# A change to a kernel

A Trainium2 kernel in raw Bass. Each change is traced through the code before it is run; then its result is given, and at the end why.

## The inputs

From the reference program:

~~~python
kernel_name = 'mk_sandwich_d1_jaxref_r8_70da3d'
~~~

The reference program's inputs, by name, type and shape:

~~~text
L0_attn_x: float32 [4, 512, 256]
L0_attn_Wqkv: float32 [256, 768]
L0_attn_Wlr: float32 [256, 12]
L0_attn_Wm: float32 [256, 4]
L0_attn_bm: float32 [4]
L0_attn_Ws: float32 [256, 4]
L0_attn_bs: float32 [4]
L0_attn_Wo: float32 [256, 256]
L0_attn_w0: float32 [4, 64, 64]
L0_attn_w1: float32 [4, 64, 64]
L0_attn_w2: float32 [4, 64, 64]
L0_attn_o_norm_g: float32 [64]
L0_attn_qk_scale: float32 [256, 2]
L0_attn_qk_offset: float32 [256, 2]
L0_ffn_proj1: float32 [1024, 256]
L0_ffn_proj1_bias: float32 [1024]
L0_ffn_proj2: float32 [256, 1024]
L0_ffn_proj2_bias: float32 [256]
L0_ffn_gate_w: float32 [256, 8]
~~~

## The kernel

This version passes the check below. Parts that the changes do not touch are left out, as marked.

~~~python
from contextlib import ExitStack
import numpy as np
import concourse.bass as bass
from concourse import mybir
F32 = mybir.dt.float32
ALU = mybir.AluOpType
ACT = mybir.ActivationFunctionType
AX = mybir.AxisListType
P = 128
BATCH, SEQ, DIM = 4, 512, 256
CHUNK = 128
CHUNKS = SEQ // CHUNK
HD = 64
NH = DIM // HD
KC = DIM // P
# ... lines 16 to 39 left out
RAISED_AHEAD = dict(
    tensor=("ct_ps", "dh_ps", "dw_ps", "f2_ps", "fw_ps", "gba_ps", "mm_ps", "nt_ps", "out_ps", "pt_ps", "s_ps", "tr_ps", "v_ps",
            "xT_ps", "x_ps"),
    scalar=("A", "W1D", "WT", "XT", "att_T", "cT", "dh", "h", "lr_log", "one_t", "pT", "qk_raw", "xn2T", "xnT"),
    vector=("B", "X", "comb", "dgba", "dsig", "el", "f2", "fw_silu", "gT", "lr", "masked", "mm", "mom", "ms", "psum_r", "silu",
            "ss", "ssq", "ttt_T", "v_raw", "wo_n", "yg"),
# ... lines 46 to 48 left out
RISES = dict(
    ln1_stats=1, ln1_mv=1, ln1_var=1, ln1_rstd=1, xn=1, xT_ps=2, xnT=2,
    lr_neg=1, lr_exp=1, lr_log=1, lr=1, ms_tanh=1, ms=1, mm_ps=1, mm=1, decayed=3,
    qk_ps=4, qk_raw=4, v_ps=4, v_raw=4, sig=4, silu=4, sq=4, ssq=4, nq=4, nq_eps=4, rq=4, qn=4, klv=4,
    tr_ps=10, att_T=4, ttt_T=6,
    gba_ps=2, gba_tanh=2, dh_ps=1, dh=1, sg=2, el=2, one_t=2, dhbm=2, dsig=2, dgba=2, dw_ps=3,
    fw_ps=2, fw_tanh=2, fw_silu=2, gT=2, out_ps=2, out_sq=1, out_ms=1, out_var=1, out_rs=1, out_f=1, y=1, yg=1,
    mom=3, mom_sq=3, mom_ss=3, ss_ps=3, ss=3, fro=3, fro_eps=3, rfro=3, x0=3,
    xt_ps=15, XT=15, a_ps=15, A=15, b_ps=15, B=15, x_ps=15, X=15, V=3,
    u_sq=3, u_ss=3, u_n=3, u_eps=3, u_r=3, u_f=3, W=3, w_ps=3, WT=3, W1D=1,
    s_ps=4, masked=4, neg_max=4, prob=4, psum_r=4, pt_ps=4, pT=4, pv_ps=4, comb=4, ct_ps=4, cT=4,
    k_prev=1, v_prev=1, m_prev=1,
    wo_ps=4, wo_st=4, wo_mv=4, wo_var=4, wo_rstd=4, wo_n=4, x1=4,
    l2_st=4, l2_mv=4, l2_var=4, l2_rstd=4, xn2=4, nt_ps=4, xn2T=4, f1_ps=8, h=8,
    f2_ps=4, f2=4, f2_st=4, f2_mv=4, f2_var=4, f2_rstd=4, f2_n=4, outb=4,
# ... lines 64 to 68 left out
FIRST = steps("""
    XT LN1 QK.0 LNX ZS VV.0 SI.0 MT.0 WI QK.1 VV.1 NQ.0 QK.2 SI.1 VV.2 QK.3 SI.2 VV.3 SM NQ.1 SP NQ.2 NR.0 WX.0 SI.3
# ... lines 71 to 73 left out
BODY = steps("""
    GB.0 LN1 FE.0 FW.0 EL.0 DH GB.1 LNX FW.1 S.0 XT FE.1 ELB.0 EL.1 DW.0 S.1 ELB.1 OUT.0 OUT.1 DW.1 OE MU.0 MU.1 S.2
# ... lines 76 to 91 left out
WORK_BANKS = {"XT": 2, "MM": 1, "QK": 1, "VV": 1, "TR": 1, "S": 1, "PT": 1, "PV": 1, "CT": 1, "WO": 1, "NT": 1,
              "F1": 1, "F2": 1, "MT": 1}
UPDATE_BANKS = ("SS", "TX", "NB", "NX", "WX")
UPD0, UPD1, GRAM0, GRAM1 = 4, 5, 6, 7
def bank_plan(steps):
    plan, held, turn, upd_turn = {}, set(), 0, 0
    for step in steps:
# ... lines 99 to 118 left out
        elif kind in UPDATE_BANKS:
            plan[step] = [UPD0 + upd_turn % 2]
            upd_turn += 1
    return plan
def layer_kernel(nc, x, Wqkv, Wlr, Wm, bm, Ws, bs, Wo, w0, w1, w2, o_norm_g, qk_scale, qk_offset,
                 proj1, proj1_bias, proj2, proj2_bias, out):
    with ExitStack() as ctx:
# ... lines 126 to 170 left out
        xnT = sb("xnT", KC, BATCH * P)
# ... lines 172 to 178 left out
        mm = sb("mm", 8)
# ... lines 180 to 193 left out
        WT02 = sb("WT02", BATCH, 2, 2, 2, HD)
        W1T = sb("W1T", BATCH, 2, 2, HD)
        W1D = sb("W1D", BATCH, 2, 2, HD)
# ... lines 197 to 203 left out
        ss = sb("ss", 3, 8)
# ... lines 205 to 207 left out
        X = sb("X", 3, 8, HD)
        XT = sb("XT", 3, 8, HD)
        A = sb("A", 3, 8, HD)
        B = sb("B", 3, 8, HD)
# ... lines 212 to 216 left out
        masked = sb("masked", 2, 2, 2 * P)
# ... lines 218 to 221 left out
        pT = sb("pT", 2, 2, 2, P)
# ... lines 223 to 232 left out
        xn2T = sb("xn2T", KC, BATCH * P)
# ... lines 234 to 241 left out
        w_in = share(X, 0, 3, 2, HD)
        sg, dhbm = share(X, 0, 2, 8, HD), share(XT, 512, 2, 8, HD)
        gT = share(pT, 0, 2, 4, P)
        hidden = (share(A, 1024, 8, HD), share(X, 1024, 8, HD))
        sq = share(y, 0, 2, 2 * DIM)
        cT = share(aqT, 0, 2, KC, P)
        dh = share(A, 0, 2, 2, 2, 2, HD)
        fw_t = share(B, 0, 2, 512)
        fw_s = fw_t
        out_sq = share(B, 0, 2, 8, HD)
        m_sq, u_sq, U, V = XT, B, A, decayed
        rows_a = sb("rows_a", BATCH, DIM)
        wo_n = f2 = f2_n = outb = rows_a
        rows_b = sb("rows_b", BATCH, DIM)
        xn = xn2 = comb = rows_b
        prob = masked
        qn = silu
        raised_ahead = {name for names in RAISED_AHEAD.values() for name in names}
        S = {name: Signal(sem("s_" + name), n, int(name in raised_ahead)) for name, n in RISES.items()}
# ... lines 261 to 267 left out
        def wait_apart(eng, *waits):
            waits = [(sem_, n if isinstance(n, int) else eng.to_reg(n)) for sem_, n in filter(None, waits)]
            eng.wait_ge(consts, 1)
            for sem_, n in waits:
                eng.wait_ge(sem_, n)
# ... lines 273 to 278 left out
        def _(sp):
            for name in RAISED_AHEAD["sync"]:
                sp.sem_inc(S[name].sem)
            sp.dma_start(x_in[:, :, :], rows(0)).then_inc(S["x_in"].sem, 16)
            sp.dma_start(wqkv[:, :, 0:3 * DIM], Wqkv.rearrange("(k p) n -> p k n", p=P)).then_inc(ld_qkv, 16)
            sp.dma_start(wsmall[:, :, 0:12], Wlr.rearrange("(k p) n -> p k n", p=P)).then_inc(ld_small, 16)
            sp.dma_start(wsmall[:, :, 12:16], Wm.rearrange("(k p) n -> p k n", p=P)).then_inc(ld_small, 16)
            sp.dma_start(wsmall[:, :, 16:20], Ws.rearrange("(k p) n -> p k n", p=P)).then_inc(ld_small, 16)
            sp.dma_start(small_bias[:, 12:16], bm.partition_broadcast(P)).then_inc(ld_misc, 16)
            sp.dma_start(small_bias[:, 16:20], bs.partition_broadcast(P)).then_inc(ld_misc, 16)
            sp.dma_start(g_raw[:, :], o_norm_g.partition_broadcast(P)).then_inc(ld_misc, 16)
            sp.dma_start(b2[:, :], proj2_bias.partition_broadcast(P)).then_inc(ld_misc, 16)
            sp.dma_start(qk_sc[:, :, :], qk_scale.rearrange("(k p) n -> p k n", p=P)).then_inc(ld_misc, 16)
            sp.dma_start(qk_of[:, :, :], qk_offset.rearrange("(k p) n -> p k n", p=P)).then_inc(ld_misc, 16)
            sp.dma_start(b1[:, :], proj1_bias.rearrange("(k p) -> p k", p=P), allow_slow_non_contiguous=True).then_inc(ld_misc, 16)
            sp.wait_ge(ld_qkv, 16)
            for n, w in enumerate((w1, w2, w0)):
                for i in range(2):
                    sp.dma_start(w_in[64 * i:64 * i + 64, n, :, :], w[2 * i:2 * i + 2, :, :].rearrange("j r d -> r j d"))\
                        .then_inc(ld_w, 16)
            sp.dma_start(p1_raw[:, :, :], proj1.rearrange("(n p) e -> p n e", p=P)).then_inc(ld_p1, 16)
            sp.dma_start(p2_raw[:, :, :], proj2.rearrange("(k p) n -> p k n", p=P)).then_inc(ld_p2, 16)
            sp.dma_start(wo[:, :, :], Wo.rearrange("(k p) n -> p k n", p=P)).then_inc(ld_wo, 16)
            sp.dma_start(x1[:, :, :], rows(0)).then_inc(S["x_again"].sem, 16)
            def stores(c):
                for b in range(BATCH):
                    sp.wait_ge(*S["outb"](c, b + 1))
                    sp.dma_start(out[b, bass.ts(c, CHUNK), :], outb[:, b, :]).then_inc(S["stored"].sem, 16)
            def rows_in(c):
                sp.wait_ge(*S["xn"](c - 1, 1))
                sp.dma_start(x_in[:, :, :], rows(c)).then_inc(S["x_in"].sem, 16)
# ... lines 310 to 316 stand in the diff
            stores(CHUNKS - 2)
            rows_again(CHUNKS - 1)
            stores(CHUNKS - 1)
            sp.wait_ge(*S["stored"](CHUNKS, 0))
        @block.tensor
        def _(pe):
            for name in RAISED_AHEAD["tensor"]:
                pe.sem_inc(S[name].sem)
            owner = {}
            def free(bank, signal, c, n, covered_by=()):
                last = owner.get(bank)
                owner[bank] = (signal, c, n)
                return None if last is None or last[0] in covered_by else S[last[0]](*last[1:])
            def take(bank, signal, c, n, covered_by=()):
                last = free(bank, signal, c, n, covered_by)
# ... lines 332 to 344 stand in the diff
                    ps = take(bank[k], "xnT", c, k + 1)
                    for b in range(BATCH):
                        mm_ = pe.transpose(ps[:, b * P:(b + 1) * P], xn[:, b, k * P:(k + 1) * P], ident[:, :])
                    mm_.then_inc(S["xT_ps"].sem, 1)
            def MM(bank, c):
                ps = BANK[bank[0]]
                wait_apart(pe, free(bank[0], "mm", c, 1), S["ms"](c, 1))
                for i in range(2):
                    mm_ = pe.matmul(ps[64 * i:64 * i + 64, 0:8], ones_avg[:, :],
                                    ms[:, :, 2 * i:2 * i + 2], start=True, stop=True)
                mm_.then_inc(S["mm_ps"].sem, 1)
            def QK(bank, c, b):
                pe.wait_ge(ld_qkv, 16)
                ps = take(bank[0], "qk_raw", c, b + 1)
                pe.wait_ge(*S["xnT"](c, 2))
                for k in range(KC):
                    mm_ = pe.matmul(ps, xnT[:, k, b * P:(b + 1) * P], wqkv[:, k, 0:512], start=(k == 0), stop=(k == KC - 1))
                mm_.then_inc(S["qk_ps"].sem, 1)
            def VV(bank, c, b):
                pe.wait_ge(ld_small, 48)
                ps = take(bank[0], "v_raw", c, b + 1)
                for k in range(KC):
                    mm_ = pe.matmul(ps[:, 0:DIM + SMALL], xnT[:, k, b * P:(b + 1) * P], wqkv[:, k, 512:],
                                    start=(k == 0), stop=(k == KC - 1))
                mm_.then_inc(S["v_ps"].sem, 1)
            def TR(bank, c, u):
                if u < 4:
                    ps = take(bank[0], "att_T", c, u + 1)
                    pe.wait_ge(*S["qk_raw"](c, 4))
                else:
                    ps = take(bank[0], "ttt_T", c, u - 3)
                    pe.wait_ge(*S["qn"](c, 4))
                for b in range(BATCH):
                    if u < 4:
                        src = raw[:, b, u * P:(u + 1) * P]
                    elif u < 8:
                        src = qn[:, b, (u - 4) * P:(u - 3) * P]
                    else:
                        src = silu[:, b, 512 + (u - 8) * P:512 + (u - 7) * P]
# ... lines 384 to 390 stand in the diff
                        mm_ = pe.matmul(BANK[2 * bp + y_][:, j * 256:(j + 1) * 256], tttT[:, 1, j, b, :], WT02[:, b, j, :, :, :],
# ... lines 392 to 398 stand in the diff
                        mm_ = pe.matmul(BANK[GRAM0 + b // 2][:, at:at + P], tttT[:, 2, j, b, :], W1D[:, b, j, :, :],
# ... lines 400 to 406 stand in the diff
                            b = 2 * bp + y_
                            at = (y_ * 2 + j) * P
                            mm_ = pe.matmul(ps[:, at:at + P], WT02[:, b, j, kind, :, :], tttT[:, 0, j, b, :],
                                            start=True, stop=True)
                mm_.then_inc(S["fw_ps"].sem, 1)
            def OUT(c, bp):
                if bp == 0:
                    wait_apart(pe, free(2, "yg", c, 1), free(3, "yg", c, 1), S["gT"](c, 1))
                else:
                    wait_apart(pe, S["gT"](c, 2))
                for y_ in range(2):
                    for j in range(2):
                        b = 2 * bp + y_
                        at = (y_ * 2 + j) * P
                        mm_ = pe.matmul(BANK[2 + bp][:, at:at + P], gT[:, bp, 2 * y_ + j, :], W1T[:, b, j, :, :],
                                        start=True, stop=True)
                mm_.then_inc(S["out_ps"].sem, 1)
            def DW(c, bp):
                for g, bank, left, right, ready in ((G_W1, GRAM0, vl1, hidden, "el"), (G_W2, GRAM1, dhbm, kl2, "dhbm"),
                                                    (G_W0, 0, dgba, kl0, "dgba")):
                    wait_apart(pe, free(bank, "mom", c, g + 1) if bp == 0 else None, S[ready](c, bp + 1))
                    for y_ in range(2):
                        b = 2 * bp + y_
                        for j in range(2):
                            for i in range(2):
                                hd = 2 * i + j
# ... lines 433 to 438 left out
            def SS(bank, c, g):
                ps = take(bank[0], "ss", c, g + 1)
                pe.wait_ge(*S["mom_ss"](c, g + 1))
                pe.matmul(ps[:, 0:8], ones_blk[:, :], m_ss[:, g, :], start=True, stop=True).then_inc(S["ss_ps"].sem, 1)
            def TX(bank, c, it, g):
                ps = take(bank[0], "XT", c, 3 * it + g + 1, ("X",) if it else ())
                if it == 0:
                    pe.wait_ge(*S["x0"](c, g + 1))
                else:
                    pe.wait_ge(*S["X"](c, 3 * (it - 1) + g + 1))
                for b in range(BATCH):
                    mm_ = pe.transpose(ps[:, b * P:(b + 1) * P], X[:, g, 2 * b:2 * b + 2, :], ident[:, :])
                mm_.then_inc(S["xt_ps"].sem, 1)
            def NA(c, it, g):
                wait_apart(pe, free(GRAM0, "A", c, 3 * it + g + 1, ("mom", "A")), free(GRAM1, "A", c, 3 * it + g + 1),
                           S["XT"](c, 3 * it + g + 1))
                for b in range(BATCH):
                    for i, j in ((0, 0), (1, 1), (0, 1), (1, 0)):
                        half_ = XT[64 * j:64 * j + 64, g, 2 * b + i, :]
                        mm_ = pe.matmul(BANK[GRAM0 + j][64 * i:64 * i + 64, b * HD:(b + 1) * HD], half_, half_,
                                        start=True, stop=True)
                mm_.then_inc(S["a_ps"].sem, 1)
            def NB(bank, c, it, g):
                ps = BANK[bank[0]]
                wait_apart(pe, free(bank[0], "B", c, 3 * it + g + 1), S["A"](c, 3 * it + g + 1))
                for slot in range(8):
                    for i in range(2):
                        a = A[64 * i:64 * i + 64, g, slot, :]
                        mm_ = pe.matmul(ps[64 * i:64 * i + 64, slot * HD:(slot + 1) * HD], a, a, start=True, stop=True)
                mm_.then_inc(S["b_ps"].sem, 1)
            def NX(bank, c, it, g):
                ps = BANK[bank[0]]
                wait_apart(pe, free(bank[0], "X", c, 3 * it + g + 1, ("B",)), S["B"](c, 3 * it + g + 1))
                for slot in range(8):
                    for i in range(2):
                        mm_ = pe.matmul(ps[64 * i:64 * i + 64, slot * HD:(slot + 1) * HD], B[64 * i:64 * i + 64, g, slot, :],
                                        X[64 * i:64 * i + 64, g, slot, :], start=True, stop=True)
                mm_.then_inc(S["x_ps"].sem, 1)
            def WX(bank, c, g):
                ps = take(bank[0], "WT", c, g + 1)
                pe.wait_ge(*S["W"](c, g + 1))
                for b in range(BATCH):
                    mm_ = pe.transpose(ps[:, b * P:(b + 1) * P], W[:, g, 2 * b:2 * b + 2, :], ident[:, :])
                mm_.then_inc(S["w_ps"].sem, 1)
# ... lines 483 to 489 stand in the diff
                    mm_ = pe.matmul(ps[:, hd * 256:(hd + 1) * 256], aqT[:, hd, b, :], akT[:, hd, b, :, :], start=True, stop=True)
                mm_.then_inc(S["s_ps"].sem, 1)
            def PT(bank, c, b):
                ps = take(bank[0], "pT", c, b + 1)
                pe.wait_ge(*S["prob"](c, b + 1))
                for n in range(4):
                    mm_ = pe.transpose(ps[:, n * P:(n + 1) * P], prob[:, b % 2, n // 2, (n % 2) * P:(n % 2 + 1) * P], ident[:, :])
                mm_.then_inc(S["pt_ps"].sem, 1)
            def PV(bank, c, b):
                ps = take(bank[0], "comb", c, b + 1, ("pT",))
                if b == 0:
                    pe.wait_ge(*S["v_prev"](c, 0))
                    pe.wait_ge(state_zeroed, 1)
                pe.wait_ge(*S["pT"](c, b + 1))
                for hd in range(NAH):
                    for n in range(2):
                        val = v_prev[:, b, hd * P:(hd + 1) * P] if n == 0 else raw[:, b, 512 + hd * P:512 + (hd + 1) * P]
                        mm_ = pe.matmul(ps[:, hd * P:(hd + 1) * P], pT[:, b % 2, hd, n, :], val, start=(n == 0), stop=(n == 1))
                mm_.then_inc(S["pv_ps"].sem, 1)
            def CT(bank, c, b):
                ps = take(bank[0], "cT", c, b + 1, ("comb",))
                pe.wait_ge(*S["comb"](c, b + 1))
                for k in range(KC):
                    mm_ = pe.transpose(ps[:, k * P:(k + 1) * P], comb[:, b, k * P:(k + 1) * P], ident[:, :])
                mm_.then_inc(S["ct_ps"].sem, 1)
            def WO(bank, c, b):
                pe.wait_ge(ld_wo, 16)
                ps = take(bank[0], "wo_n", c, b + 1, ("cT",))
                pe.wait_ge(*S["cT"](c, b + 1))
                for k in range(KC):
                    mm_ = pe.matmul(ps[:, 0:DIM], cT[:, b % 2, k, :], wo[:, k, :], start=(k == 0), stop=(k == KC - 1))
                mm_.then_inc(S["wo_ps"].sem, 1)
            def NT(bank, c, b):
                ps = take(bank[0], "xn2T", c, b + 1)
                pe.wait_ge(*S["xn2"](c, b + 1))
                for k in range(KC):
                    mm_ = pe.transpose(ps[:, k * P:(k + 1) * P], xn2[:, b, k * P:(k + 1) * P], ident[:, :])
                mm_.then_inc(S["nt_ps"].sem, 1)
            def MT(bank, c, n):
                ps = take(bank[0], "mlp_T", c, n + 1)
                pe.wait_ge(ld_p1 if n < 4 else ld_p2, 16)
                for q in range(4):
                    if n < 4:
                        blk = p1_raw[:, 4 * (n % 2) + q, (n // 2) * P:(n // 2 + 1) * P]
                    else:
                        col = (2 * (n - 4) + q // 2) * P
                        blk = p2_raw[:, q % 2, col:col + P]
                    mm_ = pe.transpose(ps[:, q * P:(q + 1) * P], blk, ident[:, :])
                mm_.then_inc(S["mt_ps"].sem, 1)
            def F1(bank, c, n, part=None):
                at, k_th = (slice(0, 512), n + 1) if part is None else (slice(256 * part, 256 * part + 256), HC * part + n + 1)
                ps = take(bank[0], "h", c, k_th, ("xn2T",) if n == 0 else ())
                if n == 0:
                    pe.wait_ge(*S["xn2T"](c, 2 if part == 0 else 4))
                for k in range(KC):
# ... lines 545 to 552 stand in the diff
                for n in range(HC):
                    mm_ = pe.matmul(ps[:, 0:DIM], h[:, n, b * P:(b + 1) * P], p2T[:, n, :], start=(n == 0), stop=(n == HC - 1))
                mm_.then_inc(S["f2_ps"].sem, 1)
            of_next = {"XT": XT_, "MM": MM, "QK": QK, "VV": VV, "TR": TR, "WX": WX, "MT": MT}
            of_this = {"GB": GB, "DH": DH, "FW": FW, "OUT": OUT, "DW": DW, "SS": SS, "TX": TX, "NA": NA, "NB": NB, "NX": NX,
                       "S": SC, "PT": PT, "PV": PV, "CT": CT, "WO": WO, "NT": NT, "F1": F1, "F2": F2}
            def run(steps, c):
                plan = bank_plan(steps)
                for step in steps:
                    kind, *arg = step
                    bank = [plan[step]] if step in plan else []
                    if kind in of_next:
                        of_next[kind](*bank, c + 1, *arg)
                    elif kind in of_this:
                        of_this[kind](*bank, c, *arg)
# ... lines 568 to 577 stand in the diff
            for name in RAISED_AHEAD["scalar"]:
                act.sem_inc(S[name].sem)
            def copy(dst, src):
                return act.activation(dst, src, ACT.Copy)
            def XT_(bank, c):
                for k in range(KC):
                    act.wait_ge(*S["xT_ps"](c, k + 1))
                    if k == 0:
                        act.wait_ge(*S["v_ps"](c, 0))
                    copy(xnT[:, k, :], BANK[bank[k]]).then_inc(S["xnT"].sem, 1)
            def SP(c):
                act.preload_act_table_set("natural_log_exp_and_others")
                act.wait_ge(*S["lr_neg"](c, 1))
                act.activation(lr_exp[:, :, :], lr_neg[:, :, :], ACT.Exp).then_inc(S["lr_exp"].sem, 1)
                act.wait_ge(*S["lr_exp"](c, 1))
                act.activation(lr_log[:, :, :], lr_exp[:, :, :], ACT.Ln, bias=1.0).then_inc(S["lr_log"].sem, 1)
            def MS(c):
                act.preload_act_table_set("gelu_and_others")
                act.wait_ge(*S["v_raw"](c, 4))
                act.activation(ms_t[:, :, :], small[:, :, 12:20], ACT.Tanh, scale=0.5).then_inc(S["ms_tanh"].sem, 1)
            def QK(bank, c, b):
                act.wait_ge(*S["qk_ps"](c, b + 1))
                act.wait_ge(*S["tr_ps"](c, 0))
                act.wait_ge(*S["silu"](c, 0))
                copy(raw[:, b, 0:512], BANK[bank[0]]).then_inc(S["qk_raw"].sem, 1)
            def SI(c, b):
                act.wait_ge(*S["v_raw"](c, b + 1))
                act.wait_ge(*S["qk_raw"](c, b + 1))
# ... lines 606 to 611 left out
            def SQ(c, b):
# ... lines 613 to 615 left out
                if b == 0:
                    act.wait_ge(*S["comb"](c, 0))
                act.activation(sq[:, b % 2, :], silu[:, b, 0:512], ACT.Square).then_inc(S["sq"].sem, 1)
            def TR(bank, c, u):
# ... lines 620 to 631 left out
                act.activation(dst, ps.rearrange("p (b t) -> p b t", b=BATCH), ACT.Identity,
                               bias=qk_of[:, hd, kind:kind + 1], scale=qk_sc[:, hd, kind:kind + 1]).then_inc(S["att_T"].sem, 1)
# ... lines 634 to 642 left out
            def DH(c):
                act.wait_ge(*S["dh_ps"](c, 1))
                act.wait_ge(*S["dhbm"](c, 0))
                for bp in range(2):
                    for j in range(2):
                        last = copy(dh[:, bp, :, :, j, :], gram[:, bp, :].rearrange("p (y j r d) -> p y j r d", y=2, j=2, r=2)[:, :, j, :, :])
                last.then_inc(S["dh"].sem, 1)
# ... lines 650 to 658 left out
            def MU(c, g):
                act.wait_ge(*S["mom"](c, g + 1))
                act.activation(m_sq[:, g, :, :], M[:, g, :, :], ACT.Square).then_inc(S["mom_sq"].sem, 1)
            def TX(bank, c, it, g):
                act.wait_ge(*S["xt_ps"](c, 3 * it + g + 1))
                copy(XT[:, g, :, :], BANK[bank[0]].rearrange("p (s d) -> p s d", d=HD)).then_inc(S["XT"].sem, 1)
            def NA(c, it, g):
                act.wait_ge(*S["a_ps"](c, 3 * it + g + 1))
                if it:
                    act.wait_ge(*S["B"](c, 3 * (it - 1) + g + 1))
                copy(A[:, g, :, :].rearrange("p (b j) d -> p j b d", j=2),
                     gram[:, :, 0:256].rearrange("p j (b d) -> p j b d", d=HD)).then_inc(S["A"].sem, 1)
            def RN(c, g):
                act.wait_ge(*S["X"](c, 3 * (NIT - 1) + g + 1))
                act.activation(u_sq[:, g, :, :], U[:, g, :, :], ACT.Square).then_inc(S["u_sq"].sem, 1)
            def WX(bank, c, g):
# ... lines 675 to 686 left out
                last.then_inc(S["WT"].sem, 1)
                if g == G_W1:
                    act.wait_ge(*S["dh_ps"](c, 0))
                    for r in range(2):
                        last = copy(W1D[64 * r:64 * r + 64, :, :, r, :],
                                    W[64 * r:64 * r + 64, G_W1, :, :].rearrange("p (b j) d -> p b j d", j=2))
                    last.then_inc(S["W1D"].sem, 1)
            def SC(c, b):
# ... lines 695 to 702 left out
                for hd in range(NAH):
                    last = act.activation(prob[:, b % 2, hd, :], masked[:, b % 2, hd, :], ACT.Exp, bias=nmax[:, b, hd:hd + 1],
                                          scale=SCALE, accum_out=psums[:, b, hd:hd + 1])
                last.then_inc(S["prob"].sem, 1)
            def PT(bank, c, b):
# ... lines 708 to 710 left out
                copy(pT[:, b % 2, :, :, :].rearrange("p h n t -> p (h n t)"), BANK[bank[0]]).then_inc(S["pT"].sem, 1)
            def CT(bank, c, b):
# ... lines 713 to 715 left out
                copy(cT[:, b % 2, :, :].rearrange("p k t -> p (k t)"), BANK[bank[0]][:, 0:256]).then_inc(S["cT"].sem, 1)
            def NT(bank, c, b):
                act.wait_ge(*S["nt_ps"](c, b + 1))
                copy(xn2T[:, :, b * P:(b + 1) * P], BANK[bank[0]][:, 0:256].rearrange("p (k t) -> p k t", k=KC))\
                    .then_inc(S["xn2T"].sem, 1)
# ... lines 721 to 726 left out
                act.wait_ge(*S["mt_ps"](c, n + 1))
                if n < 4:
                    last = copy(p1T[:, n // 2, (n % 2) * 512:(n % 2 + 1) * 512], BANK[bank[0]])
                else:
                    last = copy(p2T[:, 2 * (n - 4):2 * (n - 4) + 2, :].rearrange("p a b -> p (a b)"), BANK[bank[0]])
                last.then_inc(S["mlp_T"].sem, 1)
            def F1(bank, c, n, part=None):
                at, k_th = (slice(0, 512), n + 1) if part is None else (slice(256 * part, 256 * part + 256), HC * part + n + 1)
                act.wait_ge(*S["f1_ps"](c, k_th))
                if n == 0:
                    act.wait_ge(*S["f2_ps"](c, 0))
                act.activation(h[:, n, at], BANK[bank[0]][:, at], ACT.Gelu, bias=b1[:, n:n + 1]).then_inc(S["h"].sem, 1)
            of_next = {"XT": XT_, "SP": SP, "MS": MS, "QK": QK, "SI": SI, "NQ": SQ, "TR": TR, "WX": WX, "WI": WI, "MT": MT}
            of_this = {"GB": GB, "DH": DH, "FW": FW, "OE": OE, "MU": MU, "TX": TX, "NA": NA, "RN": RN, "S": SC, "PT": PT,
                       "CT": CT, "NT": NT, "F1": F1}
            READS = ("XT", "QK", "TR", "WX", "MT", "TX", "PT", "CT", "NT", "F1")
            def run(steps, c):
                plan = bank_plan(steps)
                for step in steps:
                    kind, *arg = step
                    bank = [plan[step]] if kind in READS else []
                    if kind in of_next:
                        of_next[kind](*bank, c + 1, *arg)
                    elif kind in of_this:
                        of_this[kind](*bank, c, *arg)
            act.preload_act_table_set("gelu_and_others")
# ... lines 753 to 759 stand in the diff
        def _(dve):
            for name in RAISED_AHEAD["vector"]:
                dve.sem_inc(S[name].sem)
            def stt(out_, in0, scalar, in1, op0, op1):
                return dve.scalar_tensor_tensor(out=out_, in0=in0, scalar=scalar, in1=in1, op0=op0, op1=op1)
            def LN1(c):
                dve.wait_ge(*S["x_in"](c, 16))
                dve.wait_ge(*S["xT_ps"](c, 0))
                for b in range(BATCH):
                    last = dve.bn_stats(st1[:, b, :], x_in[:, b, :])
                last.then_inc(S["ln1_stats"].sem, 1)
                wait_apart(dve, S["ln1_stats"](c, 1))
                for b in range(BATCH):
                    last = dve.bn_aggr(mv1[:, b, :], st1[:, b, :])
                last.then_inc(S["ln1_mv"].sem, 1)
            def LNX(c):
                dve.wait_ge(*S["ln1_rstd"](c, 1))
                for b in range(BATCH):
                    last = dve.tensor_scalar(xn[:, b, :], x_in[:, b, :], mv1[:, b, 0:1], rstd1[:, b:b + 1],
                                             ALU.subtract, ALU.mult)
                last.then_inc(S["xn"].sem, 1)
            def SM(c):
                dve.wait_ge(*S["v_raw"](c, 4))
                dve.wait_ge(*S["lr_log"](c, 0))
                z = small[:, :, 0:12]
# ... lines 785 to 795 left out
            def MM(bank, c):
                dve.wait_ge(*S["mm_ps"](c, 1))
                dve.wait_ge(*S["decayed"](c, 0))
                dve.tensor_copy(mm[:, :], BANK[bank[0]][:, 0:8]).then_inc(S["mm"].sem, 1)
            def VV(bank, c, b):
# ... lines 801 to 807 left out
                dve.tensor_tensor(small[:, b, :], BANK[bank[0]][:, DIM:DIM + SMALL], small_bias[:, :], ALU.add)\
                    .then_inc(S["v_raw"].sem, 1)
# ... lines 810 to 819 left out
            def NQ(c, b):
                dve.wait_ge(*S["sq"](c, b + 1))
                dve.tensor_reduce(ssq[:, b, :], sq[:, b % 2, :].rearrange("p (h d) -> p h d", d=HD), AX.X, ALU.add)\
# ... lines 823 to 828 left out
            def TR(bank, c, u):
# ... lines 830 to 838 left out
                dve.tensor_copy(tttT[:, kind, j, :, :].rearrange("p b t -> p (b t)"), ps).then_inc(S["ttt_T"].sem, 1)
            def EL(c, bp):
# ... lines 841 to 844 left out
                dhs = dh[:, bp, :, :, :, :].rearrange("p y r j d -> p (y r) (j d)")
# ... lines 846 to 850 left out
                dve.wait_ge(*S["dh"](c, 1))
# ... lines 852 to 854 left out
                stt(pairs(gms[:, bp, :, :]), pairs(sg[:, bp, :, :]), -0.5, gba, ALU.mult, ALU.add).then_inc(S["el"].sem, 1)
            def ELB(c, bp):
                dve.wait_ge(*S["one_t"](c, bp + 1))
                dve.wait_ge(*S["el"](c, bp + 1))
# ... lines 859 to 861 left out
            def FE(c, bp):
# ... lines 863 to 866 left out
                dve.tensor_tensor(gT[:, bp, :, :].rearrange("p s t -> p (s t)"), fw_s[:, bp, :], upd[1][:, :], ALU.mult)\
                    .then_inc(S["gT"].sem, 1)
            def OE(c):
                dve.wait_ge(*S["out_sq"](c, 1))
                dve.tensor_reduce(out_ms[:, :, :].rearrange("p b h -> p (b h)"),
                                  out_sq[:, :, :, :].rearrange("p r s d -> p (r s) d"), AX.X, ALU.add)\
                    .then_inc(S["out_ms"].sem, 1)
                dve.wait_ge(*S["comb"](c, 0))
# ... lines 875 to 879 left out
                last.then_inc(S["yg"].sem, 1)
            def OY(c):
                dve.wait_ge(*S["yg"](c, 1))
# ... lines 883 to 885 left out
            def MU(c, g):
                bank = (GRAM0, GRAM1, 0)[g]
                dve.wait_ge(*S["dw_ps"](c, g + 1))
                dve.wait_ge(*S["decayed"](c + 1, 0))
                dve.tensor_tensor(M[:, g, :, :], BANK[bank].rearrange("p (s d) -> p s d", d=HD), decayed[:, g, :, :], ALU.add)\
                    .then_inc(S["mom"].sem, 1)
            def SS(bank, c, g):
                ps = BANK[bank[0]]
                dve.wait_ge(*S["ss_ps"](c, g + 1))
                dve.tensor_copy(ss[:, g, :], ps[:, 0:8]).then_inc(S["ss"].sem, 1)
            def MR(c, g):
                dve.wait_ge(*S["mom_sq"](c, g + 1))
                dve.tensor_reduce(m_ss[:, g, :], m_sq[:, g, :, :], AX.X, ALU.add).then_inc(S["mom_ss"].sem, 1)
            def SN(c, g):
# ... lines 900 to 905 left out
                dve.tensor_tensor(X[:, g, :, :], M[:, g, :, :], bcast(rfro[:, g, :], HD), ALU.mult).then_inc(S["x0"].sem, 1)
            def NB(bank, c, it, g):
# ... lines 908 to 911 left out
                stt(B[:, g, :, :], ps, NS_F[it], A[:, g, :, :], ALU.mult, ALU.add).then_inc(S["B"].sem, 1)
            def NX(bank, c, it, g):
                ps = BANK[bank[0]].rearrange("p (s d) -> p s d", d=HD)
                dve.wait_ge(*S["x_ps"](c, 3 * it + g + 1))
                if it < NIT - 1:
                    stt(X[:, g, :, :], ps, NS_E[it], X[:, g, :, :], ALU.mult, ALU.add).then_inc(S["X"].sem, 1)
                else:
                    dve.wait_ge(*S["V"](c, g + 1))
                    stt(U[:, g, :, :], ps, NS_E[it] * NS_S, V[:, g, :, :], ALU.mult, ALU.add).then_inc(S["X"].sem, 1)
            def NV(c, g):
                dve.wait_ge(*S["X"](c, 3 * (NIT - 2) + g + 1))
                stt(V[:, g, :, :], X[:, g, :, :], NS_S, W[:, g, :, :], ALU.mult, ALU.add).then_inc(S["V"].sem, 1)
            def RN(c, g):
                dve.wait_ge(*S["u_sq"](c, g + 1))
                dve.tensor_reduce(u_ss[:, g, :], u_sq[:, g, :, :], AX.X, ALU.add).then_inc(S["u_ss"].sem, 1)
# ... lines 927 to 936 left out
            def SC(bank, c, b):
                ps = BANK[bank[0]]
                wait_apart(dve, S["s_ps"](c, b + 1), S["pt_ps"](c, max(b - 1, 0)), S["m_prev"](c, 0))
                for hd in range(NAH):
                    last = dve.tensor_tensor_reduce(masked[:, b % 2, hd, :], ps[:, hd * 256:(hd + 1) * 256], mask[:, :], 1.0,
                                                    -3.0e38, ALU.add, ALU.max, smax[:, b, hd:hd + 1])
                last.then_inc(S["masked"].sem, 1)
                dve.wait_ge(*S["masked"](c, b + 1))
                dve.tensor_scalar(nmax[:, b, :], smax[:, b, :], -SCALE, None, ALU.mult).then_inc(S["neg_max"].sem, 1)
            def PT(c, b):
                dve.wait_ge(*S["prob"](c, b + 1))
                dve.wait_ge(*S["comb"](c, 0))
                dve.reciprocal(rsums[:, b, :], psums[:, b, :]).then_inc(S["psum_r"].sem, 1)
            def PV(bank, c, b):
# ... lines 951 to 955 left out
                for hd in range(NAH):
                    last = stt(comb[:, b, hd * P:(hd + 1) * P], ps[:, hd * P:(hd + 1) * P], rsums[:, b, hd:hd + 1],
                               y[:, b, 2 * hd:2 * hd + 2, :].rearrange("p h d -> p (h d)"), ALU.mult, ALU.add)
                last.then_inc(S["comb"].sem, 1)
# ... lines 960 to 966 left out
            def WON(c, b):
# ... lines 968 to 970 left out
                dve.tensor_scalar(wo_n[:, b, :], wo_ps[b][:, 0:DIM], mv2[:, b, 0:1], rstd2[:, b:b + 1], ALU.subtract, ALU.mult)\
                    .then_inc(S["wo_n"].sem, 1)
# ... lines 973 to 988 left out
            def ZS(c):
                for t in (WT02, W1T, W1D):
# ... lines 991 to 995 left out
            def WN(c):
                dve.wait_ge(*S["w_sq"](c, 1))
                dve.tensor_reduce(row_ss[:, :, :], u_sq[:, :, 0:2, :], AX.X, ALU.add).then_inc(S["w_ss"].sem, 1)
            def F2(bank, c, b):
                ps = BANK[bank[0]]
                dve.wait_ge(*S["f2_ps"](c, b + 1))
                dve.tensor_tensor(f2[:, b, :], ps[:, 0:DIM], b2[:, :], ALU.add).then_inc(S["f2"].sem, 1)
                dve.wait_ge(*S["f2"](c, b + 1))
                dve.bn_stats(st4[:, b, :], f2[:, b, :]).then_inc(S["f2_st"].sem, 1)
                wait_apart(dve, S["f2_st"](c, b + 1))
                dve.bn_aggr(mv4[:, b, :], st4[:, b, :]).then_inc(S["f2_mv"].sem, 1)
            def F2N(c, b):
                dve.wait_ge(*S["f2_rstd"](c, b + 1))
                dve.wait_ge(*S["outb"](c, 0))
                dve.tensor_scalar(f2_n[:, b, :], f2[:, b, :], mv4[:, b, 0:1], rstd4[:, b:b + 1], ALU.subtract, ALU.mult)\
                    .then_inc(S["f2_n"].sem, 1)
            of_next = {"LN1": LN1, "SM": SM, "SP": SP, "MS": MS, "MM": MM, "VV": VV, "SI": SI, "NQ": NQ, "NR": NR, "TR": TR, "LNX": LNX, "WI": WI, "WN": WN, "ZS": ZS}
            of_this = {"EL": EL, "ELB": ELB, "FE": FE, "OE": OE, "OY": OY, "MU": MU, "MR": MR, "RM": RM, "SS": SS, "SN": SN, "NB": NB, "NX": NX,
                       "NV": NV, "RN": RN, "S": SC, "PT": PT, "PV": PV, "WO": WO, "WON": WON, "L2": L2, "L2N": L2N, "F2": F2,
                       "F2N": F2N}
            READS = ("MM", "VV", "TR", "SS", "NB", "NX", "S", "PV", "WO", "F2")
            def run(steps, c):
                plan = bank_plan(steps)
                for step in steps:
                    kind, *arg = step
                    bank = [plan[step]] if kind in READS else []
                    if kind in of_next:
                        of_next[kind](*bank, c + 1, *arg)
                    elif kind in of_this:
                        of_this[kind](*bank, c, *arg)
            dve.wait_ge(consts, 1)
            run(FIRST, -1)
# ... lines 1028 to 1034 stand in the diff
        def _(pool):
            for name in RAISED_AHEAD["gpsimd"]:
                pool.sem_inc(S[name].sem)
            def tt(out_, in0, in1, op=ALU.mult):
                return pool.tensor_tensor(out_, in0, in1, op)
            def rsqrt(c, n, mv, var, rstd, ready, mid, done, sl):
                wait_apart(pool, S[ready](c, n))
                pool.tensor_scalar(var[:, sl], mv[:, sl, 1], LN_EPS, None, ALU.add).then_inc(S[mid].sem, 1)
                pool.wait_ge(*S[mid](c, n))
                k = sl.stop - sl.start
                tt(rstd[:, sl], var[:, sl], neg_half[:, 0:k], ALU.pow).then_inc(S[done].sem, 1)
            def LN1(c):
                rsqrt(c, 1, mv1, var1, rstd1, "ln1_mv", "ln1_var", "ln1_rstd", slice(0, BATCH))
            def MP(c):
                pool.wait_ge(state_zeroed, 1)
                pool.wait_ge(*S["mm"](c, 1))
                pool.wait_ge(*S["mom"](c, 0))
                pool.wait_ge(*S["X"](c, 0))
                for g in range(3):
                    tt(decayed[:, g, :, :], M[:, g, :, :], bcast(mm[:, :], HD)).then_inc(S["decayed"].sem, 1)
            def NQ(c, b):
                pool.wait_ge(*S["ssq"](c, b + 1))
                tt(nq[:, b, :], ssq[:, b, :], half[:, 0:8], ALU.pow).then_inc(S["nq"].sem, 1)
            def NR(c, b):
                pool.wait_ge(*S["rq"](c, b + 1))
                tt(qn[:, b, 0:512].rearrange("p (h d) -> p h d", d=HD), silu[:, b, 0:512].rearrange("p (h d) -> p h d", d=HD),
# ... lines 1061 to 1073 left out
            def EL(c, bp):
                pool.wait_ge(*S["sg"](c, bp + 1))
                pool.wait_ge(*S["dh"](c, 1))
                tt(dhbm[:, bp, :, :], dh[:, bp, :, :, :, :].rearrange("p y r j d -> p (y r j) d"), sg[:, bp, :, :])\
# ... lines 1078 to 1087 left out
            def SS(c, g):
                pool.wait_ge(*S["ss"](c, g + 1))
                tt(fro[:, g, :], ss[:, g, :], half[:, 0:8], ALU.pow).then_inc(S["fro"].sem, 1)
# ... lines 1091 to 1093 left out
            def PRV(c):
# ... lines 1095 to 1099 left out
                wait_apart(pool, S["masked"](c, 4))
# ... lines 1101 to 1103 left out
            def WON(c, b):
                pool.wait_ge(*S["wo_n"](c, b + 1))
                if b == 0:
                    pool.wait_ge(*S["x_again"](c, 16))
                tt(x1[:, b, :], wo_n[:, b, :], x1[:, b, :], ALU.add).then_inc(S["x1"].sem, 1)
# ... lines 1109 to 1117 left out
                pool.wait_ge(*S["f2_n"](c, b + 1))
                tt(outb[:, b, :], f2_n[:, b, :], x1[:, b, :], ALU.add).then_inc(S["outb"].sem, 1)
            of_next = {"LN1": LN1, "MP": MP, "NQ": NQ, "NR": NR, "KL": KL, "WN": WN}
            of_this = {"EL": EL, "OE": OE, "SS": SS, "RN": RN, "PRV": PRV, "WO": WO, "WON": WON,
                       "L2": L2, "F2": F2, "F2N": F2N}
            def run(steps, c):
                for kind, *arg in steps:
                    if kind in of_next:
                        of_next[kind](c + 1, *arg)
                    elif kind in of_this:
                        of_this[kind](c, *arg)
            pool.memset(small_bias[:, 0:12], BASE_LR_INV)
            for t, v in ((ident, 0.0), (ones_blk, 0.0), (ones_avg, 0.5 / CHUNK), (half, 0.5), (neg_half, -0.5),
                         (mask_prev, 0.0), (mask, 0.0)):
                last = pool.memset(t[:, :], v)
            last.then_inc(zeroed, 1)
            pool.wait_ge(zeroed, 1)
            pool.affine_select(out=ident[:, :], in_=ident[:, :], compare_op=ALU.not_equal, fill=1.0, base=0,
                               pattern=[[-1, P]], channel_multiplier=1)
            pool.affine_select(out=mask_prev[:, :], in_=mask_prev[:, :], compare_op=ALU.is_ge, fill=NEG, base=0,
                               pattern=[[1, P]], channel_multiplier=-1)
            pool.affine_select(out=mask[:, P:2 * P], in_=mask[:, P:2 * P], compare_op=ALU.is_ge, fill=NEG, base=0,
                               pattern=[[-1, P]], channel_multiplier=1)
            pool.memset(mask[:, 0:P], NEG)
            pool.memset(ones_blk[0:64, 0:64], 1.0).then_inc(zeroed, 1)
            pool.wait_ge(zeroed, 2)
# ... lines 1144 to 1150 stand in the diff
        'L0_attn_w0', 'L0_attn_w1', 'L0_attn_w2', 'L0_attn_o_norm_g', 'L0_attn_qk_scale', 'L0_attn_qk_offset',
        'L0_ffn_proj1', 'L0_ffn_proj1_bias', 'L0_ffn_proj2', 'L0_ffn_proj2_bias']
def kernel(**inputs):
    import concourse.bacc as _bacc
    from concourse.bass_utils import run_bass_kernel_spmd as _run
    nc = _bacc.Bacc("TRN2", target_bir_lowering=False, num_devices=1)
    arrays, args = {}, []
    for name in _INS:
        a = np.ascontiguousarray(inputs[name])
        arrays[f"in_{name}_dram"] = a
        args.append(nc.dram_tensor(f"in_{name}_dram", a.shape, mybir.dt.from_np(a.dtype), kind="ExternalInput").ap())
    args.append(nc.dram_tensor("out_0_dram", (BATCH, SEQ, DIM), F32, kind="ExternalOutput").ap())
    layer_kernel(nc, *args)
    r = _run(nc, [arrays], core_ids=[0])
    return r.results[0]["out_0_dram"]
~~~

## The check

Each version is built for the chip and then run in the instruction-level simulator with its race detector on. The run must end, and the outputs must be finite and agree with the reference within bounds. A version can fail by a data race, a semaphore race, a deadlock, NaN or inf, wrong values, a read of memory that it has not written, or a refusal by the build. The simulator fills memory that was never written with NaN and refuses most reads of bytes that still belong to an earlier tile.

## Change 1, to the kernel above

~~~diff
--- before.py
+++ after.py
@@ -310,7 +310,7 @@
             def rows_again(c):
                 sp.dma_start(x1[:, :, :], rows(c)).then_inc(S["x_again"].sem, 16)
             rows_in(1)
-            with sp.Fori(0, CHUNKS - 2) as c:
+            for c in range(CHUNKS - 2):
                 rows_in(c + 2)
                 stores(c)
                 rows_again(c + 1)
@@ -332,13 +332,6 @@
                 if last is not None:
                     pe.wait_ge(*last)
                 return BANK[bank]
-            def all_read_out(c):
-                for name in ("el", "dh", "mom", "gT", "yg", "masked", "pT", "comb", "cT", "wo_n", "xn2T", "h", "f2", "ss",
-                             "XT", "A", "B", "X"):
-                    pe.wait_ge(*S[name](c, 0))
-                for name in ("xnT", "mm", "qk_raw", "v_raw", "att_T", "ttt_T", "WT", "W1D"):
-                    pe.wait_ge(*S[name](c + 1, 0))
-                owner.clear()
             def XT_(bank, c):
                 pe.wait_ge(*S["xn"](c, 1))
                 for k in range(KC):
@@ -384,7 +377,8 @@
                     mm_ = pe.transpose(ps[:, b * P:(b + 1) * P], src, ident[:, :])
                 mm_.then_inc(S["tr_ps"].sem, 1)
             def GB(c, bp):
-                wait_apart(pe, free(2 * bp, "el", c, bp + 1), free(2 * bp + 1, "el", c, bp + 1))
+                wait_apart(pe, free(2 * bp, "el", c, bp + 1), free(2 * bp + 1, "el", c, bp + 1),
+                           S["WT"](c, 3) if bp == 0 else None, S["ttt_T"](c, 4) if bp == 0 else None)
                 for y_ in range(2):
                     for j in range(2):
                         b = 2 * bp + y_
@@ -392,7 +386,7 @@
                                         start=True, stop=True)
                 mm_.then_inc(S["gba_ps"].sem, 1)
             def DH(c):
-                wait_apart(pe, free(GRAM0, "dh", c, 1, ("A", "dh")), free(GRAM1, "dh", c, 1))
+                wait_apart(pe, free(GRAM0, "dh", c, 1, ("A", "dh")), free(GRAM1, "dh", c, 1), S["W1D"](c, 1), S["ttt_T"](c, 6))
                 for b in range(BATCH):
                     for j in range(2):
                         at = ((b % 2) * 2 + j) * P
@@ -400,7 +394,7 @@
                                         start=True, stop=True)
                 mm_.then_inc(S["dh_ps"].sem, 1)
             def FW(c, bp):
-                wait_apart(pe, free(UPD0, "gT", c, bp + 1, ("gT",)), free(UPD1, "gT", c, bp + 1))
+                wait_apart(pe, free(UPD0, "gT", c, bp + 1, ("gT",)), free(UPD1, "gT", c, bp + 1), S["WT"](c, 3), S["ttt_T"](c, 2))
                 for ps, kind in ((BANK[UPD0], 0), (BANK[UPD1], 1)):
                     for y_ in range(2):
                         for j in range(2):
@@ -483,7 +477,7 @@
             def SC(bank, c, b):
                 ps = take(bank[0], "masked", c, b + 1)
                 if b == 0:
-                    pe.wait_ge(*S["att_T"](c + 1, 0))
+                    pe.wait_ge(*S["att_T"](c, 4))
                     pe.wait_ge(*S["k_prev"](c, 0))
                     pe.wait_ge(state_zeroed, 1)
                 for hd in range(NAH):
@@ -545,8 +539,7 @@
                     mm_ = pe.matmul(ps[:, at], p1T[:, k, n * P:(n + 1) * P], xn2T[:, k, at], start=(k == 0), stop=(k == KC - 1))
                 mm_.then_inc(S["f1_ps"].sem, 1)
             def F2(bank, c, b):
-                last_chunk = isinstance(c, int)
-                new = b == 0 or (last_chunk and b == 2)
+                new = b == 0 or (c == CHUNKS - 1 and b == 2)
                 ps = take(bank[0], "f2", c, b + 1, ("h",) if new else ())
                 if new:
                     pe.wait_ge(*S["h"](c, HC if b == 0 else 2 * HC))
@@ -568,10 +561,8 @@
             pe.wait_ge(consts, 1)
             run(FIRST, -1)
             pe.wait_ge(*S["mlp_T"](0, 8))
-            with pe.Fori(0, CHUNKS - 1) as c:
-                all_read_out(c)
+            for c in range(CHUNKS - 1):
                 run(BODY, c)
-            all_read_out(CHUNKS - 1)
             run(LAST, CHUNKS - 1)
         @block.scalar
         def _(act):
@@ -753,7 +744,7 @@
             act.wait_ge(consts, 1)
             run(FIRST, -1)
             act.wait_ge(*S["w_ss"](0, 1))
-            with act.Fori(0, CHUNKS - 1) as c:
+            for c in range(CHUNKS - 1):
                 run(BODY, c)
             run(LAST, CHUNKS - 1)
         @block.vector
@@ -1028,7 +1019,7 @@
             dve.tensor_scalar(g_half[:, :], g_raw[:, :], 0.5, None, ALU.mult).then_inc(folded, 1)
             dve.wait_ge(*S["w_norm"](0, 1))
             dve.wait_ge(folded, 1)
-            with dve.Fori(0, CHUNKS - 1) as c:
+            for c in range(CHUNKS - 1):
                 run(BODY, c)
             run(LAST, CHUNKS - 1)
         @block.gpsimd
@@ -1144,7 +1135,7 @@
             pool.memset(ones_blk[64:128, 64:128], 1.0).then_inc(consts, 1)
             pool.wait_ge(consts, 1)
             run(FIRST, -1)
-            with pool.Fori(0, CHUNKS - 1) as c:
+            for c in range(CHUNKS - 1):
                 run(BODY, c)
             run(LAST, CHUNKS - 1)
 _INS = ['L0_attn_x', 'L0_attn_Wqkv', 'L0_attn_Wlr', 'L0_attn_Wm', 'L0_attn_bm', 'L0_attn_Ws', 'L0_attn_bs', 'L0_attn_Wo',
~~~

### Trace

1. The hunks, in order.
   - sync: `Fori(0, CHUNKS - 2)` becomes a Python loop; it touches `x_in`, `x1`, `outb`, `stored`.
   - tensor: `all_read_out` goes, with its 26 waits and `owner.clear()`.
   - `GB`: bp 0 gains waits `WT(c,3)` and `ttt_T(c,4)`.
   - `DH`: gains `W1D(c,1)` and `ttt_T(c,6)`.
   - `FW`: gains `WT(c,3)` and `ttt_T(c,2)`.
   - `SC`: `att_T(c+1,0)` becomes `att_T(c,4)`.
   - `F2`: the last-chunk test becomes `c == CHUNKS - 1`.
   - The tensor, scalar, vector and gpsimd loops over `BODY` become Python loops, and the tensor calls to `all_read_out` go.

2. Loop trips. CHUNKS = 4. Sync runs c = 0, 1, with `rows_in(2)`, `rows_in(3)`, `stores(0)`, `stores(1)`, `rows_again(1)`, `rows_again(2)`; then `stores(2)`, `rows_again(3)`, `stores(3)` follow as before. The compute engines run BODY for c = 0, 1, 2 and LAST with 3. These are the trips the Fori loops made, and `wait_apart` accepts integers directly. Nothing is skipped or repeated.

3. Do the new values equal the old ones? The Signal class is left out, but RISES gives rises per chunk: `WT=3`, `W1D=1`, `att_T=4`, `ttt_T=6`. One chunk's full count is the next chunk's zero count, so `WT(c,3)` matches `WT(c+1,0)`, `W1D(c,1)` matches `W1D(c+1,0)`, and `att_T(c,4)` matches `att_T(c+1,0)`. At c = 0, with one raised ahead, the WT threshold is 4; at c = 2 it is 10. The old loop entry demanded these same values before any BODY step, so they are reachable without a PE step of BODY c. No new wait can deadlock.

4. `F2`. Formerly `isinstance(c, int)` was true only in LAST. Now every c is an integer, so the old test would have made chunk 0 wait `h(0,16)` at b = 2. The new test gives False for c = 0, 1, 2 and True for c = 3, so BODY waits `h(c,HC)` once, as before, and LAST waits HC and then 2*HC. The tensor code prints no other type test on `c`; left-out lines cannot be checked.

5. PSUM banks without the barrier. Can a bank be rewritten while an earlier chunk's data is still being read? `owner` is no longer cleared, so the first `free` of a bank in BODY 1 returns the readout signal of its last user in BODY 0, with that user's own c stored (`c+1` for `of_next` steps). A bank that returned None after `clear()` now returns a real wait, except where `covered_by` suppresses it.

6. `covered_by` across chunks.
   - `NX` skips `B` and waits `B(c,3*it+g+1)`, above every count of chunk c-1.
   - `CT` skips `comb` and waits `comb(c,b+1)`. `WO` skips `cT` and waits `cT(c,b+1)`. `PV` skips `pT` and waits `pT(c,b+1)`.
   - `F2` skips `h` only when `new`, and then waits `h(c,HC)`. `F1` skips `xn2T` and waits at least `xn2T(c,2)`.
   - `DH` skips `A` on GRAM0. If GRAM1's owner is also `A`, that wait is the same one. If another step has taken GRAM1 since, that step waited for `A` on the same queue. `GB.0`'s `WT(c,3)` also comes after all of chunk c-1's A.
   - `FW` skips `gT` on UPD0; UPD1 carries the same `gT` value.

   In each case a newer count of the same signal is awaited on PE. The banks hold.

7. SBUF operands PE used to get from the barrier. `GB` reads `tttT[:,1]` and `WT02`; `GB.0` leads BODY and waits for both. `ttt_T(c,4)` covers the first four units; `FW` needs two, `DH` six, and each asks for that. `OUT` reads `W1T` after `FW.0`'s wait for all three `WT` rises. `DH` reads `W1D` and waits for it. `SC` waits for `att_T`.

8. `v_raw` is no longer awaited by name, yet `PV` reads `raw[:, b, 512+...]`. Is that still ordered? For u >= 4, `TR` on PE waits `qn(c,4)`. That comes from Pool's `NR` after `rq`, which rests on `ssq`, then `sq`, then `silu`, and scalar's `SI` begins with `v_raw(c,b+1)`. `GB.0`'s `ttt_T(c,4)` follows that `TR`. So all four `v_raw` rises precede `PV`. Likewise `QK` itself waits `xnT(c,2)`. `VV` has no own `xnT` wait; FIRST prints `QK.0` before `VV.0`. BODY's placement of that pair is left out, but the old barrier for chunk c sat before BODY c and demanded chunk c's `xnT`, not the chunk c+1 rows which `VV` reads there, so its removal does not affect that read.

9. Other engines that leaned on PE being late. The aliases are the risk: `dh` over A, `fw_t` and `out_sq` over B, `sg` over X, `dhbm` over XT, with U = A and `u_sq` = B. Scalar's `DH` waits only `dh_ps(c,1)` and `dhbm(c,0)` before writing A elements 0 to 1023, groups 0 and 1, where chunk c-1 kept U. `W1D(c,1)` itself rises on a copy of group W1 only. However, PE passed `GB.0` first, needing `WT(c,3)`: each `WX` waits `W(c,g+1)`, whose normalisation follows `u_ss` and `u_sq`, hence the last X and every reader of A, B and XT. `gba_ps`, `fw_ps` and `dh_ps` all come later in PE's order, and the Trainium skill's PSUM page says matmuls start and complete in program order. So `sg`, `fw_t`, `dh` and `dhbm` stay after the old contents.

10. Tail data. `gT` lies over `pT`; its DVE write uses `fw_ps` results, issued after PE's previous `PV`. `LNX` overwrites `xn2` (rows_b) of chunk c-1; DVE has already waited `f2_ps(c-1,4)` in its own `F2`, which follows `NT` on PE. `xn2T` is rewritten after `nt_ps(c,b+1)`, later on PE than the previous `F1`. `h` is guarded by `f2_ps(c,0)`. `yg` waits `comb(c,0)`. `raw[:, b, 0:512]` is guarded by `tr_ps(c,0)` and `silu(c,0)`.

11. `DW` reads `vl1`, `kl2` and `kl0` from Pool's `KL`. The barrier never listed `klv`. Pool finishes `KL(c)` in BODY c-1, and the Pool-fed chain through `x1` and `xn2` reaches PE at `NT` in that body if `KL` precedes it; `dhbm(c)` also follows. Part of `DW` and of the step list is left out, so this rests on waits the change leaves in place.

12. Increments stay with one producer per signal, and no memory is added. The riskiest new access is scalar's write of `dh` into A; `S["WT"](c, 3) if bp == 0 else None` in `GB`, ahead of `DH` on PE, closes it. The printed lines show every dropped wait replaced directly or transitively; the forecast is a pass, with some doubt for unseen steps.

Verdict before the run: it passes the check (chance of passing: 88 in 100).

### Result

The version passed the check. It also gave the right result on a Trainium2 chip.

## Why change 1 passed

A near version failed with a data race:

~~~text
RaceCondition: Single-core race (core 0)
READ(WT02) without proper synchronization with prior op WRITE(WT02) which is Activation instruction #43, but this READ is only synchronized with Activation instructions through #42.
Prior Instruction I-4743 : ACT Activation wait:S[s_gba_ps]>=1 out=[dt.float32@WT02_set:[[2048, 64], [256, 8], [1, 64]]] in=[dt.float32@upd0_set:[[512, 64], [1, 512]], 0, 1, 0] func=ActivationFunctionType.Copy 
[cut]
~~~

From that version to this one:

~~~diff
--- before.py
+++ after.py
@@ -378,5 +378,6 @@
                 mm_.then_inc(S["tr_ps"].sem, 1)
             def GB(c, bp):
-                wait_apart(pe, free(2 * bp, "el", c, bp + 1), free(2 * bp + 1, "el", c, bp + 1))
+                wait_apart(pe, free(2 * bp, "el", c, bp + 1), free(2 * bp + 1, "el", c, bp + 1),
+                           S["WT"](c, 3) if bp == 0 else None, S["ttt_T"](c, 4) if bp == 0 else None)
                 for y_ in range(2):
                     for j in range(2):
@@ -386,5 +387,5 @@
                 mm_.then_inc(S["gba_ps"].sem, 1)
             def DH(c):
-                wait_apart(pe, free(GRAM0, "dh", c, 1, ("A", "dh")), free(GRAM1, "dh", c, 1))
+                wait_apart(pe, free(GRAM0, "dh", c, 1, ("A", "dh")), free(GRAM1, "dh", c, 1), S["W1D"](c, 1), S["ttt_T"](c, 6))
                 for b in range(BATCH):
                     for j in range(2):
@@ -394,5 +395,5 @@
                 mm_.then_inc(S["dh_ps"].sem, 1)
             def FW(c, bp):
-                wait_apart(pe, free(UPD0, "gT", c, bp + 1, ("gT",)), free(UPD1, "gT", c, bp + 1))
+                wait_apart(pe, free(UPD0, "gT", c, bp + 1, ("gT",)), free(UPD1, "gT", c, bp + 1), S["WT"](c, 3), S["ttt_T"](c, 2))
                 for ps, kind in ((BANK[UPD0], 0), (BANK[UPD1], 1)):
                     for y_ in range(2):
@@ -477,5 +478,5 @@
                 ps = take(bank[0], "masked", c, b + 1)
                 if b == 0:
-                    pe.wait_ge(*S["att_T"](c + 1, 0))
+                    pe.wait_ge(*S["att_T"](c, 4))
                     pe.wait_ge(*S["k_prev"](c, 0))
                     pe.wait_ge(state_zeroed, 1)
~~~

The change drops `all_read_out(c)`, which held PE before each `BODY` until `S["WT"](c + 1, 0)`, that is until all three `WT` rises of chunk c. The weakest spot is `GB.0`, first in `BODY`: its matmuls read `WT02[:, b, j, :, :, :]`, which scalar fills by copies after PE's `WX`. The `free(...)` calls record `el` as the bank's next readout and return a wait on the bank's previous owner; they only settle who may reuse a PSUM bank and say nothing about `WT02`.

The new `S["WT"](c, 3) if bp == 0 else None` restores that order. One chunk has `WT=3` rises and one is raised ahead, so at c = 0 the threshold is 4, the value the old barrier asked.

The near version lacked this operand, along with the other waits added to `GB`, `DH` and `FW`; its `SC` wait on `att_T(c + 1, 0)` has the same value as `att_T(c, 4)`. Its message names a READ of `WT02` against scalar's instruction #43, a `Copy` from `upd0_set`, with the reader synchronized only through #42. The reader is cut; likely it is `GB` of chunk 0, since `GB.0` leads `BODY` and the copy waits `S[s_gba_ps]>=1`, a chunk 0 zero count. `FW` reads `WT02` too and, in the version that passed, waits `S["WT"](c, 3)` itself; in `BODY` it comes after `GB.0` on PE, so there that wait is not the first guard.

The deciding rule comes from the message: a read must be ordered after the write. The chip run reported separately was right.

The trace in hindsight. Step 7 decided it: it pairs `GB`'s read of `WT02` with its wait for all three `WT` rises. Step 3 showed the new `WT`, `W1D` and `att_T` thresholds equal the old ones; `ttt_T(c, 4)` in `GB` and `ttt_T(c, 2)` in `FW` are lower than the old barrier's `ttt_T(c + 1, 0)`, so they cannot add a deadlock either.

Step 6 is false in "a newer count of the same signal is awaited on PE": `FW.1` skips `gT` on UPD0 and waits the same `gT` value through UPD1, and `DH` relies on the equal `A` wait or on `WT`. Its conclusion stands.

Step 12 ranks scalar's `dh` write as riskiest; the near run faulted at the `WT02` read, which the same line closes.

Steps 9 and 10 lean on left-out lines (normalisation, guards), and step 11 on a guess about where `KL` stands. The result settles these doubts for this schedule only.

To carry over. When a loop-entry barrier is replaced by per-step waits, list each SBUF operand the first matmuls read (here `WT02` and `tttT`) and check that a wait on its producer's count for the part they read stands before them, since a bank-reuse wait need not order that operand.
